# Phase C attention rework: one-row maximum shift, probability high parts taken straight from PSUM, reordered head stacking, and the output low part moved from Pool to Vector

A Trainium2 kernel in raw Bass, reviewed for correctness before it was run.

## The reference

~~~python
import numpy as np
import jax
import jax.numpy as jnp
def _softmax(x, axis=-1):
    return jax.nn.softmax(x, axis=axis)
def _gelu(x):
    return jax.nn.gelu(x, approximate=True)
def _silu(x):
    return jax.nn.silu(x)
def _sigmoid(x):
    return jax.nn.sigmoid(x)
def _layernorm(x, axis=-1, eps=1e-05):
    m = jnp.mean(x, axis=axis, keepdims=True)
    v = jnp.var(x, axis=axis, keepdims=True)
    return (x - m) / jnp.sqrt(v + eps)
def _scatter_add(tgt, idx, src, axis=0):
    return tgt.at[idx].add(src)
def _segment_sum(src, seg, n):
    return jax.ops.segment_sum(src, seg, n)
kernel_name = 'mk_cond_seq_d2_seqx_r2_0f648b'
def setup_inputs(seed: int=0):
    np.random.seed(seed)
    _w = jnp.asarray
    def _rec_inputs():
        import jax
        import jax.numpy as jnp
        _rk = jax.random.key(seed)
        x = 3.843e-05 + 0.9999 * jax.random.normal(jax.random.fold_in(_rk, 1), (8, 512, 512), jnp.float32)
        _lenS = 512 - jax.random.randint(jax.random.fold_in(_rk, 7), (8,), 0, max(1, 512 // 4) + 1, jnp.int32)
        _lenS2 = 512 - jax.random.randint(jax.random.fold_in(_rk, 8), (8,), 0, max(1, 512 // 4) + 1, jnp.int32)
        fside_BxS_0 = 0.0125939 + 0.993166 * jax.random.normal(jax.random.fold_in(_rk, 11), (8, 512), jnp.float32)
        cond_1024 = 0.00516053 + 0.988656 * jax.random.normal(jax.random.fold_in(_rk, 12), (8, 512), jnp.float32)
        return (x, fside_BxS_0, cond_1024)
    x, fside_BxS_0, cond_1024 = _rec_inputs()
    def _L0_cond_setup():
        import jax, jax.numpy as jnp
        import numpy as np
        B, S, D = (8, 512, 512)
        EPS = 1e-05
        def _layernorm(h, g, b):
            mu = jnp.mean(h, axis=-1, keepdims=True)
            var = jnp.mean((h - mu) ** 2, axis=-1, keepdims=True)
            return (h - mu) * jax.lax.rsqrt(var + EPS) * g + b
        key = jax.random.key(seed)
        ks = jax.random.split(key, 16)
        def lin(k, fan_in, fan_out):
            bound = 1.0 / np.sqrt(fan_in)
            k1, k2 = jax.random.split(k)
            W = jax.random.uniform(k1, (fan_in, fan_out), jnp.float32, -bound, bound)
            b = jax.random.uniform(k2, (fan_out,), jnp.float32, -bound, bound)
            return (W, b)
        Wq, bq = lin(ks[0], D, D)
        Wk, bk = lin(ks[1], D, D)
        Wv, bv = lin(ks[2], D, D)
        W1, b1 = lin(ks[3], D, 4 * D)
        W2, b2 = lin(ks[4], 4 * D, D)
        Wc, bc = lin(ks[5], 2 * D, 6 * D)
        return {'x': jax.random.normal(ks[6], (B, S, D), jnp.float32), 't': jax.random.normal(ks[7], (B, D), jnp.float32), 'c': jax.random.normal(ks[8], (B, D), jnp.float32), 'Wq': Wq, 'bq': bq, 'Wk': Wk, 'bk': bk, 'Wv': Wv, 'bv': bv, 'W1': W1, 'b1': b1, 'W2': W2, 'b2': b2, 'Wc': Wc, 'bc': bc, 'ln1_g': jnp.ones((D,), jnp.float32), 'ln1_b': jnp.zeros((D,), jnp.float32), 'ln2_g': jnp.ones((D,), jnp.float32), 'ln2_b': jnp.zeros((D,), jnp.float32)}
    _L0_cond_all = _L0_cond_setup()
    _L0_cond_in = {k: v for k, v in _L0_cond_all.items() if k in ('Wq', 'bq', 'Wk', 'bk', 'Wv', 'bv', 'W1', 'b1', 'W2', 'b2', 'Wc', 'bc', 'ln1_g', 'ln1_b', 'ln2_g', 'ln2_b')}
    del _L0_cond_all
    def _L1_cond_setup():
        import jax, jax.numpy as jnp
        import numpy as np
        DIM = 512
        HEADS = 16
        HEAD_DIM = DIM // HEADS
        MLP = 4 * DIM
        EPS = 1e-05
        def layer_norm(x, g, b):
            mu = jnp.mean(x, axis=-1, keepdims=True)
            var = jnp.var(x, axis=-1, keepdims=True)
            return (x - mu) * jax.lax.rsqrt(var + EPS) * g + b
        def rope_cos_sin(n, d):
            inv_freq = 1.0 / 10000.0 ** (jnp.arange(0, d, 2, dtype=jnp.float32) / d)
            t = jnp.arange(n, dtype=jnp.float32)
            freqs = jnp.outer(t, inv_freq)
            emb = jnp.concatenate([freqs, freqs], -1)
            return (jnp.cos(emb), jnp.sin(emb))
        def rotate_half(x):
            x1, x2 = (x[..., ::2], x[..., 1::2])
            return jnp.concatenate([-x2, x1], axis=-1)
        key = jax.random.key(seed)
        ks = jax.random.split(key, 16)
        B, N = (2, 1024)
        s = lambda fan_in: 1.0 / np.sqrt(fan_in)
        inp = {'x': jax.random.normal(ks[0], (B, N, DIM), jnp.float32), 't_emb': jax.random.normal(ks[1], (B, DIM), jnp.float32), 'norm1_g': jnp.ones((DIM,), jnp.float32), 'norm1_b': jnp.zeros((DIM,), jnp.float32), 'Wq': jax.random.normal(ks[2], (DIM, DIM), jnp.float32) * s(DIM), 'Wk': jax.random.normal(ks[3], (DIM, DIM), jnp.float32) * s(DIM), 'Wv': jax.random.normal(ks[4], (DIM, DIM), jnp.float32) * s(DIM), 'Wo': jax.random.normal(ks[5], (DIM, DIM), jnp.float32) * s(DIM), 'norm2_g': jnp.ones((DIM,), jnp.float32), 'norm2_b': jnp.zeros((DIM,), jnp.float32), 'W1': jax.random.normal(ks[6], (DIM, MLP), jnp.float32) * s(DIM), 'W2': jax.random.normal(ks[7], (MLP, DIM), jnp.float32) * s(MLP), 'ada_W': jax.random.normal(ks[8], (DIM, 6 * DIM), jnp.float32) * s(DIM), 'ada_b': jnp.zeros((6 * DIM,), jnp.float32)}
        return inp
    _L1_cond_all = _L1_cond_setup()
    _L1_cond_in = {k: v for k, v in _L1_cond_all.items() if k in ('norm1_g', 'norm1_b', 'Wq', 'Wk', 'Wv', 'Wo', 'norm2_g', 'norm2_b', 'W1', 'W2', 'ada_W', 'ada_b')}
    del _L1_cond_all
    return {'x': x, 'fside_BxS_0': fside_BxS_0, 'cond_1024': cond_1024, 'L0_cond_Wq': _L0_cond_in['Wq'], 'L0_cond_bq': _L0_cond_in['bq'], 'L0_cond_Wk': _L0_cond_in['Wk'], 'L0_cond_bk': _L0_cond_in['bk'], 'L0_cond_Wv': _L0_cond_in['Wv'], 'L0_cond_bv': _L0_cond_in['bv'], 'L0_cond_W1': _L0_cond_in['W1'], 'L0_cond_b1': _L0_cond_in['b1'], 'L0_cond_W2': _L0_cond_in['W2'], 'L0_cond_b2': _L0_cond_in['b2'], 'L0_cond_Wc': _L0_cond_in['Wc'], 'L0_cond_bc': _L0_cond_in['bc'], 'L0_cond_ln1_g': _L0_cond_in['ln1_g'], 'L0_cond_ln1_b': _L0_cond_in['ln1_b'], 'L0_cond_ln2_g': _L0_cond_in['ln2_g'], 'L0_cond_ln2_b': _L0_cond_in['ln2_b'], 'L1_cond_norm1_g': _L1_cond_in['norm1_g'], 'L1_cond_norm1_b': _L1_cond_in['norm1_b'], 'L1_cond_Wq': _L1_cond_in['Wq'], 'L1_cond_Wk': _L1_cond_in['Wk'], 'L1_cond_Wv': _L1_cond_in['Wv'], 'L1_cond_Wo': _L1_cond_in['Wo'], 'L1_cond_norm2_g': _L1_cond_in['norm2_g'], 'L1_cond_norm2_b': _L1_cond_in['norm2_b'], 'L1_cond_W1': _L1_cond_in['W1'], 'L1_cond_W2': _L1_cond_in['W2'], 'L1_cond_ada_W': _L1_cond_in['ada_W'], 'L1_cond_ada_b': _L1_cond_in['ada_b']}
def reference(x, fside_BxS_0, cond_1024, L0_cond_Wq, L0_cond_bq, L0_cond_Wk, L0_cond_bk, L0_cond_Wv, L0_cond_bv, L0_cond_W1, L0_cond_b1, L0_cond_W2, L0_cond_b2, L0_cond_Wc, L0_cond_bc, L0_cond_ln1_g, L0_cond_ln1_b, L0_cond_ln2_g, L0_cond_ln2_b, L1_cond_norm1_g, L1_cond_norm1_b, L1_cond_Wq, L1_cond_Wk, L1_cond_Wv, L1_cond_Wo, L1_cond_norm2_g, L1_cond_norm2_b, L1_cond_W1, L1_cond_W2, L1_cond_ada_W, L1_cond_ada_b):
    import jax
    import jax.numpy as jnp
    def _L0_cond_ref(x, t, c, Wq, bq, Wk, bk, Wv, bv, W1, b1, W2, b2, Wc, bc, ln1_g, ln1_b, ln2_g, ln2_b):
        import jax, jax.numpy as jnp
        import numpy as np
        B, S, D = (8, 512, 512)
        EPS = 1e-05
        def _layernorm(h, g, b):
            mu = jnp.mean(h, axis=-1, keepdims=True)
            var = jnp.mean((h - mu) ** 2, axis=-1, keepdims=True)
            return (h - mu) * jax.lax.rsqrt(var + EPS) * g + b
        dim = x.shape[-1]
        cond = jnp.concatenate([t, c], axis=-1) @ Wc + bc
        a1, g1, be1, a2, g2, be2 = jnp.split(cond[:, None, :], 6, axis=-1)
        h = _layernorm(x, ln1_g, ln1_b) * (1.0 + g1) + be1
        Q = h @ Wq + bq
        K = h @ Wk + bk
        V = h @ Wv + bv
        scores = jnp.einsum('bsd,btd->bst', Q, K) / jnp.sqrt(jnp.float32(dim))
        attn = jax.nn.softmax(scores, axis=-1) @ V
        x = x + a1 * attn
        h = _layernorm(x, ln2_g, ln2_b) * (1.0 + g2) + be2
        h = jax.nn.gelu(h @ W1 + b1, approximate=False)
        h = jax.nn.gelu(h @ W2 + b2, approximate=False)
        x = x + a2 * h
        return x
    def _L1_cond_ref(x, t_emb, norm1_g, norm1_b, Wq, Wk, Wv, Wo, norm2_g, norm2_b, W1, W2, ada_W, ada_b):
        import jax, jax.numpy as jnp
        import numpy as np
        DIM = 512
        HEADS = 16
        HEAD_DIM = DIM // HEADS
        MLP = 4 * DIM
        EPS = 1e-05
        def layer_norm(x, g, b):
            mu = jnp.mean(x, axis=-1, keepdims=True)
            var = jnp.var(x, axis=-1, keepdims=True)
            return (x - mu) * jax.lax.rsqrt(var + EPS) * g + b
        def rope_cos_sin(n, d):
            inv_freq = 1.0 / 10000.0 ** (jnp.arange(0, d, 2, dtype=jnp.float32) / d)
            t = jnp.arange(n, dtype=jnp.float32)
            freqs = jnp.outer(t, inv_freq)
            emb = jnp.concatenate([freqs, freqs], -1)
            return (jnp.cos(emb), jnp.sin(emb))
        def rotate_half(x):
            x1, x2 = (x[..., ::2], x[..., 1::2])
            return jnp.concatenate([-x2, x1], axis=-1)
        B, N, C = x.shape
        H, D = (HEADS, HEAD_DIM)
        scale = D ** (-0.5)
        mod = jax.nn.silu(t_emb) @ ada_W + ada_b
        shift_msa, scale_msa, gate_msa, shift_mlp, scale_mlp, gate_mlp = jnp.split(mod, 6, axis=-1)
        xn = layer_norm(x, norm1_g, norm1_b) * (1 + scale_msa[:, None, :]) + shift_msa[:, None, :]
        q = (xn @ Wq).reshape(B, N, H, D).transpose(0, 2, 1, 3)
        k = (xn @ Wk).reshape(B, N, H, D).transpose(0, 2, 1, 3)
        v = (xn @ Wv).reshape(B, N, H, D).transpose(0, 2, 1, 3)
        cos, sin = rope_cos_sin(N, D)
        q = q * cos + rotate_half(q) * sin
        k = k * cos + rotate_half(k) * sin
        attn = jnp.einsum('bhnd,bhmd->bhnm', q, k) * scale
        attn = jax.nn.softmax(attn, axis=-1)
        out = jnp.einsum('bhnm,bhmd->bhnd', attn, v)
        out = out.transpose(0, 2, 1, 3).reshape(B, N, C) @ Wo
        x = x + gate_msa[:, None, :] * out
        xn = layer_norm(x, norm2_g, norm2_b) * (1 + scale_mlp[:, None, :]) + shift_mlp[:, None, :]
        mlp = jax.nn.gelu(xn @ W1, approximate=False) @ W2
        x = x + gate_mlp[:, None, :] * mlp
        return x
    x = _L0_cond_ref(x, fside_BxS_0, cond_1024, L0_cond_Wq, L0_cond_bq, L0_cond_Wk, L0_cond_bk, L0_cond_Wv, L0_cond_bv, L0_cond_W1, L0_cond_b1, L0_cond_W2, L0_cond_b2, L0_cond_Wc, L0_cond_bc, L0_cond_ln1_g, L0_cond_ln1_b, L0_cond_ln2_g, L0_cond_ln2_b)
    x = _L1_cond_ref(x, cond_1024, L1_cond_norm1_g, L1_cond_norm1_b, L1_cond_Wq, L1_cond_Wk, L1_cond_Wv, L1_cond_Wo, L1_cond_norm2_g, L1_cond_norm2_b, L1_cond_W1, L1_cond_W2, L1_cond_ada_W, L1_cond_ada_b)
    return x
_drawn_inputs = setup_inputs
def setup_inputs(seed=0):
    import zlib
    import numpy as np
    out = dict(_drawn_inputs(seed))
    spreads = {'L0_cond_ln1_g': (1.0, 0.6),
     'L0_cond_ln1_b': (0.0, 0.1),
     'L0_cond_ln2_g': (1.0, 0.6),
     'L0_cond_ln2_b': (0.0, 0.8),
     'L1_cond_norm1_g': (1.0, 0.2),
     'L1_cond_norm1_b': (0.0, 0.1),
     'L1_cond_norm2_g': (1.0, 0.2),
     'L1_cond_norm2_b': (0.0, 0.1),
     'L1_cond_ada_b': (0.0, 0.1)}
    factors = {'L0_cond_Wq': 3.433,
     'L0_cond_bq': 8.0,
     'L0_cond_Wk': 3.399,
     'L0_cond_bk': 8.0,
     'L0_cond_bv': 3.356,
     'L0_cond_b1': 8.0,
     'L0_cond_b2': 8.0,
     'L0_cond_bc': 5.898}
    for name, (base, spread) in spreads.items():
        noise = np.random.default_rng([zlib.crc32(name.encode()), seed]).standard_normal(out[name].shape)
        drawn = base * np.exp(spread * noise) if base else spread * noise
        out[name] = jnp.asarray(drawn.astype(out[name].dtype))
    for name, factor in factors.items():
        out[name] = (out[name] * factor).astype(out[name].dtype)
    return out
~~~

## The kernel before

This version passed the check below.

Parts that the change does not touch are left out, as marked.

~~~python
from contextlib import ExitStack
import concourse.bass as bass
import numpy as np
from concourse import mybir
F32 = mybir.dt.float32
F32R = mybir.dt.float32r
ACT = mybir.ActivationFunctionType
ALU = mybir.AluOpType
AX = mybir.AxisListType
B, S, D = 8, 512, 512
P = 128
KC = D // P
TT = S // P
FF = 4 * D
FC = FF // P
H = 16
HD = D // H
HG = P // HD
EPS = 1e-5
SCALE0 = float(D) ** -0.5
SCALE1 = float(HD) ** -0.5
PA, PB, PC, PD = range(4)
TURN_TRANSPOSES = [KC, KC, KC + 3 * H, KC]
W_UNITS = [6, FC, 8, FC]
W_FIRST = [0, 6, 6 + FC, 14 + FC]
# ... lines 26 to 29 left out
QKV_BANK = [4, 5, 2, 3]
QKV_FREE = [1, 1, 3, 4]
N_CONST = 21
LN_STEPS = 14
MOD_STEPS = 16
T_ORDER = [(0, 0), (0, 1), (0, 2), (1, 0), (1, 1)]
for _h in range(H):
    T_ORDER += [x for x in ((_h + 2, 0), (_h + 2, 1), (_h + 1, 2)) if x[0] < H]
T_USE = {x: i for i, x in enumerate(T_ORDER)}
def build(nc, a):
    ctx = ExitStack()
    with ctx:
        def sb(name, shape, dt=F32):
            return ctx.enter_context(nc.sbuf_tensor(name, shape, dt))
        def sem(name):
            return ctx.enter_context(nc.semaphore(name))
        R = sb("pe_operands", [P, 40960], F32R)
        W_SLOT = 2048
# ... lines 48 to 50 left out
        XH, XL = r(32768, KC, S), r(34816, KC, S)
        A_W = [[r(W_SLOT * (2 * w + part), KC, D) for part in range(2)] for w in range(3)]
        A_QH, A_QL, A_KH, A_KL, A_VH, A_VL, A_PH, A_PL = [r(12288 + 2048 * i, 4, 512) for i in range(8)]
        SLOT_OF = {PB: [(j + 14) % FC for j in range(FC)], PD: list(range(FC))}
# ... lines 55 to 57 left out
        HH = [r(36864 + 1024 * i, 512) for i in range(4)]
        HL = [r(36864 + 1024 * i + 512, 512) for i in range(4)]
        C_W = [[r(W_SLOT * (2 * w + part), KC, D) for part in range(2)] for w in range(4)]
        VS = r(16384, TT, H * 96)
        VSH = VS.rearrange("p t (h c) -> p t h c", c=96)
        QS = [r(22528 + 384 * i, TT, 96) for i in range(2)]
        KS = [r(23296 + 384 * i, TT, 96) for i in range(2)]
        QT = [r(24064 + 1024 * i, S) for i in range(3)]
        KT = [r(24576 + 1024 * i, S) for i in range(3)]
        PTH = [r(at, TT, S) for at in (27136, 36864)]
        PTL = [r(at, TT, S) for at in (29184, 38912)]
        OTH, OTL = XH, XL
        MM = sb("minus_max_split", [P, 3, TT, 2], F32R)
        ID_R = sb("identity_r", [P, P], F32R)
        F = sb("work", [P, 12288])
        def f(at, *shape):
            ap = F[:, at:at + int(np.prod(shape))]
            return ap if len(shape) == 1 else ap.rearrange("p (a b) -> p a b", b=shape[-1])
        XLN, Y, XRES = f(0, TT, D), f(2048, KC, S), f(4096, TT, D)
        TMP = [f(6144, 512), f(6656, 512)]
        GATE = f(7168, 512)
        A_P = f(7680, TT, S)
        A_VT = [f(9728, 512), f(10240, 512)]
        BV = f(10752, 512)
        HID = [f(7680 + 512 * i, 512) for i in range(4)]
        B2 = f(9728, 512)
        KF, QF = XLN, Y
        PE = [f(7680 + 512 * i, 512) for i in range(TT)]
        OA = [f(9728, 512), f(10240, 512)]
        ROT = [f(10752, 512), f(11264, 512)]
        SLD = [F[64 * (i % 2):64 * (i % 2) + 64, 10752 + 512 * (i // 2):11264 + 512 * (i // 2)] for i in range(4)]
        RC = f(11776, 512)
        STAGE = sb("weight_stage", [P, 2, 1024])
        STAGE_W = [F[:, 4096 * i:4096 * (i + 1)] for i in range(2)]
        GROW, GBIAS = F[0:B, 8192:10240], F[0:B, 10240:12288]
        COND_ROWS = F[0:B, 0:1024]
        VEC_ROWS = F[0:104, 1024:1152]
        ID_F = sb("identity", [P, P])
        MINUS_HALF = sb("minus_half", [P, TT])
        COS, SIN = sb("cos", [P, TT, HD]), sb("sin", [P, TT, HD])
        CT = sb("cond_T", [P, 8, B])
        ST_ = sb("silu_T", [P, 4, B])
        SE = sb("silu_exp", [P, 4, B])
        VEC = sb("vectors_T", [P, 104])
        MOD = sb("mod_T", [P, 4, 4, B])
        LN_SCALE = sb("ln_scale", [P, 4, KC, B])
        LN_SHIFT = sb("ln_shift", [P, 4, KC, B])
        STATS = sb("bn_stats", [P, TT, 6])
        MV = sb("mean_var", [P, TT, 2])
        VEPS, RSTD = sb("var_eps", [P, TT]), sb("rstd", [P, TT])
        MX, NB, SM, RS = sb("row_max", [P, 4]), sb("minus_scaled_max", [P, 4]), sb("row_sum", [P, 4]), sb("row_sum_inv", [P, 4])
        DEN = sb("denominators", [P, 2, HG, S // P])
        DENI = sb("denominators_inv", [P, 2, HG, S // P])
        MX1 = sb("row_max_heads", [P, 3, TT])
        PS = ctx.enter_context(nc.psum_tensor("psum", [P, 8, 512], F32))
        VECQ, VECK, VECB1 = 80, 84, 88
        x_mid = [nc.dram_tensor(f"x_after_{c}", (B, S, D), F32, kind="Internal").ap() for c in "abc"]
        gates_d = nc.dram_tensor("gates", (4, B, D), F32, kind="Internal").ap()
        den_rows, inv_rows = (nc.dram_tensor(x, (2, HG, S), F32, kind="Internal").ap() for x in ("denominator_rows", "inverse_rows"))
# ... lines 117 to 280 left out
        def _(pool):
            pool.memset(ID_F[:], 0.0).then_inc(consts, 1)
            pool.memset(MINUS_HALF[:], -0.5).then_inc(consts, 1)
            pool.wait_ge(consts, 2)
            pool.affine_select(out=ID_F[:], in_=ID_F[:], compare_op=ALU.not_equal, fill=1.0, base=0,
                               pattern=[[-1, P]], channel_multiplier=1).then_inc(consts, 1)
            def rstd(turn):
                pool.wait_ge(ln_v, LN_STEPS * turn + 10)
                pool.tensor_tensor(RSTD[:], VEPS[:], MINUS_HALF[:], ALU.pow).then_inc(ln_rstd, 1)
            def add_residual(phase, n):
                turn = seq(phase, n)
                pool.wait_ge(res_ld, 16 * (turn + 1))
                for t in range(TT):
                    if phase == PB:
                        pool.wait_ge(gate_ld, 16 * (turn + 1))
                        pool.wait_ge(b_gelu, TT * n + t + 1)
                        pool.tensor_tensor(TMP[t % 2], TMP[t % 2], GATE, ALU.mult).then_inc(res_step, 1)
                        pool.wait_ge(res_step, TT * n + t + 1)
                    else:
                        pool.wait_ge(tmp_rdy, TT * (turn) + t + 1)
                    pool.tensor_tensor(XRES[:, t], XRES[:, t], TMP[t % 2], ALU.add).then_inc(res_done, 1)
            rstd(0)
            def plain_body(phase, n, first, last):
                nxt = after(phase, n, last)
                if nxt:
                    rstd(seq(*nxt))
                add_residual(phase, n)
            def c_body(phase, n, first, last):
                for u in range(2 * TT):
                    dst = (QF, KF)[u // TT][:, u % TT]
                    pool.wait_ge(c_evac, 12 * n + u + 1)
                    pool.tensor_tensor(dst, dst, ROT[u % 2], ALU.add).then_inc(c_rope, 1)
                def low(g):
                    pool.wait_ge(c_oh, KC * n + g + 1)
                    pool.tensor_tensor(OTL[:, g], OA[g % 2], OTH[:, g].bitcast(F32), ALU.subtract).then_inc(c_ol, 1)
                for h in range(H):
                    for t in range(TT):
                        hi_done = c_pha if t % 2 == 0 else c_phd
                        pool.wait_ge(hi_done, 32 * n + 2 * h + t // 2 + 1)
                        pool.tensor_tensor(PTL[h % 2][:, t], PE[t], PTH[h % 2][:, t].bitcast(F32), ALU.subtract).then_inc(c_pl, 1)
                    if h in (7, 11, 15):
                        low(h // HG - 1)
                    if h == 14:
                        nxt = after(phase, n, last)
                        if nxt:
                            rstd(seq(*nxt))
                low(KC - 1)
                add_residual(phase, n)
            for phase in range(4):
                over_sequences(pool, c_body if phase == PC else plain_body, phase)
        @block.vector
        def _(dve):
            dve.wait_ge(consts, 3)
            dve.tensor_copy(ID_R[:], ID_F[:]).then_inc(idr_rdy, 1)
            dve.wait_ge(vec_done, 1)
            dve.tensor_copy(CT[:], PS[:, 0, 0:64].rearrange("p (k b) -> p k b", b=B)).then_inc(const_evac, 1)
            dve.tensor_copy(VEC[:], PS[:, 0, 64:168]).then_inc(const_evac, 1)
            dve.wait_ge(const_evac, 2)
            dve.wait_ge(silu_a, 1)
            dve.tensor_scalar(SE[:], SE[:], 1.0, None, ALU.add).then_inc(silu_a, 1)
            dve.wait_ge(silu_a, 2)
            dve.reciprocal(SE[:], SE[:]).then_inc(silu_a, 1)
            dve.wait_ge(silu_a, 3)
            dve.tensor_tensor(ST_[:], CT[:, 4:8], SE[:], ALU.mult).then_inc(const_evac, 1)
            def split_unit(u, dst_hi, dst_lo, w_count):
                slot = u % 2
                dve.wait_ge(w_ld[slot], w_count)
                dve.tensor_copy(dst_hi, STAGE[:, slot, :]).then_inc(w_split, 1)
                dve.wait_ge(w_split, 2 * u + 1)
                dve.tensor_tensor(dst_lo, STAGE[:, slot, :], dst_hi.bitcast(F32), ALU.subtract).then_inc(w_split, 1)
            arrived = []
            count = [0, 0]
# ... lines 353 to 367 left out
            for layer in range(2):
                dve.wait_ge(modw_done, 6 * layer + 6)
                for half in range(2):
# ... lines 371 to 374 left out
                    since(dve, mod_steps, steps)
                    dve.tensor_tensor(dst, src, bias.unsqueeze(2).broadcast_to([P, 8, B]), ALU.add).then_inc(mod_steps, 1)
                    steps += 1
                dve.wait_ge(mod_steps, steps)
                for half in range(2):
# ... lines 380 to 382 left out
                    offset = VEC[:, 52 + 8 * ln:56 + 8 * ln].unsqueeze(2).broadcast_to([P, KC, B])
                    dve.scalar_tensor_tensor(LN_SCALE[:, ln], m_g, 1.0, gain, ALU.add, ALU.mult).then_inc(mod_steps, 1)
                    dve.scalar_tensor_tensor(LN_SHIFT[:, ln], m_g, 1.0, offset, ALU.add, ALU.mult).then_inc(mod_steps, 1)
                    steps += 2
                    dve.wait_ge(mod_steps, steps)
# ... lines 388 to 420 left out
            def a_body(phase, n, first, last):
# ... lines 422 to 435 left out
                for t in range(TT + 1):
# ... lines 437 to 440 left out
                    if t >= 1:
                        dve.wait_ge(a_vhi, TT * n + t)
                        dve.tensor_tensor(A_VL[:, t - 1], A_VT[(t - 1) % 2], A_VH[:, t - 1].bitcast(F32), ALU.subtract).then_inc(a_vlo, 1)
                since(dve, a_exp, TT * n)
                since(dve, a_mx, 8 * n)
                for s in range(TT):
                    dve.wait_ge(a_s, TT * n + s + 1)
                    dve.reduce_max(MX[:, s:s + 1], PS[:, s, :], AX.X).then_inc(a_mx, 1)
                    dve.wait_ge(a_mx, 8 * n + 2 * s + 1)
                    dve.tensor_scalar(NB[:, s:s + 1], MX[:, s:s + 1], -SCALE0, None, ALU.mult).then_inc(a_mx, 1)
                dve.wait_ge(a_exp, TT * n + TT)
                since(dve, tmp_rdy, TT * turn)
                dve.reciprocal(RS[:], SM[:]).then_inc(a_rs, 1)
                for s in range(TT):
                    dve.wait_ge(a_ppa, TT * n + s + 1)
                    dve.tensor_tensor(A_PL[:, s], PS[:, 4 + s % 2, :], A_PH[:, s].bitcast(F32), ALU.subtract).then_inc(a_ppe, 1)
                if last:
                    for j in range(2):
# ... lines 459 to 463 left out
                for s in range(TT):
                    dve.wait_ge(a_pv, TT * n + s + 1)
                    tmp_free(turn, s)
                    dve.scalar_tensor_tensor(TMP[s % 2], PS[:, s, :], RS[:, s:s + 1], GATE, ALU.mult, ALU.mult).then_inc(tmp_rdy, 1)
            def mlp_body(phase, n, first, last):
                turn = seq(phase, n)
                nxt = after(phase, n, last)
                for j in range(FC):
                    if first and j + 2 < FC:
                        if j == 0:
                            dve.wait_ge(*((a_pv, TT * B) if phase == PB else (c_wo, TT * B)))
                        split_chunk(phase, j + 2)
                    dve.wait_ge(m_hi[phase], FC * n + j + 1)
                    dve.tensor_tensor(HL[j % 4], HID[j % 4], HH[j % 4].bitcast(F32), ALU.subtract).then_inc(m_lo[phase], 1)
                    if j == 7 and nxt:
                        ln_stats(seq(*nxt))
# ... lines 480 to 493 left out
                for t in range(TT):
# ... lines 495 to 497 left out
                    else:
                        dve.tensor_tensor(TMP[t % 2], PS[:, t, :], GATE, ALU.mult).then_inc(tmp_rdy, 1)
            def c_body(phase, n, first, last):
                turn = seq(phase, n)
                nxt = after(phase, n, last)
                if first:
                    dve.wait_ge(const_ld, 16 * N_CONST)
                    dve.wait_ge(m_down[PB], FC * B)
                    for i in range(3):
                        dve.memset(KT[i][96:98].bitcast(F32), 1.0).then_inc(c_ones, 1)
                    for t in range(TT):
                        dve.memset(VSH[:, t, :, HD:64].bitcast(F32), 1.0).then_inc(c_ones, 1)
                since(dve, c_on, KC * n)
                for u in range(2 * TT):
                    t = u % TT
                    dst = (QF, KF)[u // TT][:, t].rearrange("p (h d) -> p h d", d=HD)
                    src = PS[:, QKV_BANK[t], :].rearrange("p (h d) -> p h d", d=HD)
                    rot = ROT[u % 2].rearrange("p (h d) -> p h d", d=HD)
                    dve.wait_ge(c_qkv, 12 * n + u + 1)
                    since(dve, c_rope, 8 * n + u - 1)
                    if u == 0:
                        since(dve, c_oadd, H * n)
                    dve.tensor_tensor(dst, src, COS[:, t].unsqueeze(1).broadcast_to([P, H, HD]), ALU.mult).then_inc(c_rot, 1)
                    dve.tensor_tensor(rot[:, :, 0:HD // 2], src[:, :, 1::2],
                                      SIN[:, t, 0:HD // 2].unsqueeze(1).broadcast_to([P, H, HD // 2]), ALU.mult).then_inc(c_rot, 1)
                    dve.wait_ge(c_rot, 16 * n + 2 * u + 2)
                    dve.tensor_tensor(rot[:, :, HD // 2:HD], src[:, :, 0::2],
                                      SIN[:, t, HD // 2:HD].unsqueeze(1).broadcast_to([P, H, HD // 2]), ALU.mult).then_inc(c_evac, 1)
                def stack(h):
                    i = h % 2
                    dve.wait_ge(t_done, transposes_c(n, h - 2, 1))
                    cols = slice(h * HD, (h + 1) * HD)
                    for x, (src, st, hi2, lo) in enumerate(((QF, QS[i], slice(0, 2), slice(64, 96)), (KF, KS[i], slice(0, 3, 2), slice(32, 64)))):
                        out = st.rearrange("p t (c d) -> p t c d", d=HD)[:, :, hi2, :]
                        dve.tensor_copy(out, src[:, :, cols].unsqueeze(2).broadcast_to([P, TT, 2, HD])).then_inc(c_stack, 1)
                        dve.wait_ge(c_stack, 4 * (H * n + h) + 2 * x + 1)
                        dve.tensor_tensor(st[:, :, lo], src[:, :, cols], st[:, :, 0:HD].bitcast(F32), ALU.subtract).then_inc(c_stack, 1)
                def maximum(h, s):
                    if s == 0:
                        since(dve, c_mm, 2 * (H * n + max(h - 2, 0)))
                    e = TT * h + s
                    dve.wait_ge(c_s, 64 * n + e + 1)
                    dve.reduce_max(MX1[:, h % 3, s:s + 1], PS[:, e % 2, :], AX.X).then_inc(c_max, 1)
                def minus_max(h):
                    dve.wait_ge(c_max, 64 * n + TT * h + TT)
                    dve.wait_ge(t_done, transposes_c(n, h - 3, 2))
                    dve.tensor_scalar(MM[:, h % 3, :, 0], MX1[:, h % 3], -1.0, None, ALU.mult).then_inc(c_mm, 1)
                    dve.wait_ge(c_mm, 2 * (H * n + h) + 1)
                    dve.scalar_tensor_tensor(MM[:, h % 3, :, 1], MX1[:, h % 3], -1.0, MM[:, h % 3, :, 0].bitcast(F32),
                                             ALU.mult, ALU.subtract).then_inc(c_mm, 1)
                def sum_head(h):
                    g, q = h // HG, h % HG
                    if q == 0:
                        since(dve, c_ol, KC * n + g - 1)
                    dve.wait_ge(c_ocp, H * n + h + 1)
                    dve.tensor_tensor(OA[g % 2][HD * q:HD * (q + 1)], PS[64:96, 5, :], SLD[h % 4][0:HD], ALU.add).then_inc(c_oadd, 1)
                def invert(g):
                    dve.wait_ge(c_dencp, 16 * (KC * n + g + 1))
                    since(dve, c_denst, 16 * (KC * n + g - 1))
                    dve.reciprocal(DENI[:, g % 2], DEN[:, g % 2]).then_inc(c_deni, 1)
                def normalise(g):
                    dve.wait_ge(c_rcld, 64 * (KC * n + g + 1))
                    dve.wait_ge(c_oadd, H * n + HG * (g + 1))
                    dve.tensor_tensor(OA[g % 2], OA[g % 2], RC, ALU.mult).then_inc(c_on, 1)
                def v_low(t):
                    dve.wait_ge(c_vhi, TT * n + t + 1)
                    dve.tensor_tensor(VSH[:, t, :, 0:HD], PS[:, QKV_BANK[t], :].rearrange("p (h d) -> p h d", d=HD),
                                      VSH[:, t, :, 64:96].bitcast(F32), ALU.subtract).then_inc(c_evac, 1)
                def prob_hi(h, t):
                    dve.wait_ge(c_exp, 64 * n + TT * h + t + 1)
                    if t == 1:
                        since(dve, c_o, H * n + h - 1)
                    dve.tensor_copy(PTH[h % 2][:, t], PE[t]).then_inc(c_phd, 1)
                dve.wait_ge(c_rope, 8 * n + 8)
                stack(0)
# ... lines 573 to 586 left out
                for h in range(H + 2):
# ... lines 588 to 591 left out
                    if h < H:
                        prob_hi(h, 1)
                    if h + 2 < H:
                        maximum(h + 2, 0)
                        maximum(h + 2, 1)
                    if h in (6, 10, 14):
                        invert((h - 6) // HG)
                    if h in (7, 11, 15):
                        normalise((h - 7) // HG)
                    if h < H:
                        prob_hi(h, 3)
                    if h + 2 < H:
                        maximum(h + 2, 2)
                        maximum(h + 2, 3)
                    if h + 2 < H:
                        minus_max(h + 2)
                    if h == 14 and nxt:
                        ln_stats(seq(*nxt))
                    if h == 16 and nxt:
                        ln_norm(seq(*nxt))
                invert(KC - 1)
                if last:
                    for j in range(2):
                        split_chunk(PD, j)
                normalise(KC - 1)
                if nxt:
                    split_x(seq(*nxt))
                dve.wait_ge(gate_ld, 16 * (turn + 1))
                for t in range(TT):
                    dve.wait_ge(c_wo, TT * n + t + 1)
                    tmp_free(turn, t)
                    dve.tensor_tensor(TMP[t % 2], PS[:, t, :], GATE, ALU.mult).then_inc(tmp_rdy, 1)
            for phase in range(4):
                over_sequences(dve, (a_body, mlp_body, c_body, mlp_body)[phase], phase)
        @block.scalar
        def _(act):
            act.wait_ge(const_evac, 1)
            act.activation(SE[:], CT[:, 4:8], ACT.Exp, scale=-1.0).then_inc(silu_a, 1)
            def evacuate_y(phase, n):
                turn = seq(phase, n)
                since(act, xl_rdy, KC * turn)
                for k in range(KC):
                    act.wait_ge(t_done, transposes_before(phase, n) - KC + k + 1)
                    act.activation(Y[:, k], PS[:, 6 + k % 2, :], ACT.Identity,
                                   scale=LN_SCALE[:, phase, k, bass.ds(n, 1)], bias=LN_SHIFT[:, phase, k, bass.ds(n, 1)]).then_inc(y_rdy, 1)
            def split_x(phase, n, prev):
                turn = seq(phase, n)
                for k in range(KC):
                    if prev:
                        operand_free(act, *prev, k)
                    act.wait_ge(y_rdy, KC * turn + k + 1)
                    act.activation(XH[:, k], Y[:, k], ACT.Identity).then_inc(xh_rdy, 1)
            act.wait_ge(mod_steps, MOD_STEPS)
            evacuate_y(PA, 0)
            split_x(PA, 0, None)
            def a_body(phase, n, first, last):
                nxt = after(phase, n, last)
                since(act, a_s, TT * n)
                for u in range(2 * KC):
                    hi, vec = ((A_QH, VECQ), (A_KH, VECK))[u // KC]
                    k = u % KC
                    act.wait_ge(a_qkv, 12 * n + u + 1)
                    act.activation(hi[:, k], PS[:, u % 4, :], ACT.Identity, bias=VEC[:, vec + k:vec + k + 1]).then_inc(a_qkh, 1)
                since(act, a_pv, TT * n)
                for t in range(TT):
                    act.wait_ge(a_evac, 12 * n + 8 + t + 1)
                    act.activation(A_VH[:, t], A_VT[t % 2], ACT.Identity).then_inc(a_vhi, 1)
                if nxt:
                    evacuate_y(*nxt)
# ... lines 661 to 665 left out
                for s in range(TT):
                    act.wait_ge(a_pp, TT * n + s + 1)
                    act.activation(A_PH[:, s], PS[:, 4 + s % 2, :], ACT.Identity).then_inc(a_ppa, 1)
                if nxt:
                    split_x(*nxt, (phase, n))
            def mlp_body(phase, n, first, last):
                nxt = after(phase, n, last)
                for j in range(FC):
# ... lines 674 to 680 left out
                    since(act, m_down[phase], FC * n + j - 3)
                    act.activation(HH[j % 4], HID[j % 4], ACT.Identity).then_inc(m_hi[phase], 1)
                    if j == 10 and nxt:
                        evacuate_y(*nxt)
# ... lines 685 to 690 left out
            def c_body(phase, n, first, last):
# ... lines 692 to 695 left out
                def v_hi(t):
                    act.wait_ge(c_qkv, 12 * n + 8 + t + 1)
                    act.activation(VSH[:, t, :, 64:96], PS[:, QKV_BANK[t], :].rearrange("p (h d) -> p h d", d=HD), ACT.Identity).then_inc(c_vhi, 1)
                def evacuate(h, what, rows, dst):
                    act.wait_ge(t_done, transposes_c(n, h, what))
                    act.activation(dst, PS[0:rows, 6 + T_USE[h, what] % 2, :], ACT.Identity).then_inc(t_evac, 1)
                def evacuate_q(h):
                    since(act, c_st, 64 * n + TT * max(h - 2, 0))
                    evacuate(h, 0, 96, QT[h % 3][0:96])
                def evacuate_k(h):
                    evacuate(h, 1, 96, KT[h % 3][0:96])
                def evacuate_m(h):
                    evacuate(h, 2, 2, QT[h % 3][96:98])
                def copy_out(h):
                    act.wait_ge(c_o, H * n + h + 1)
                    since(act, c_oadd, H * n + h - 3)
                    since(act, c_den[h % HG], 16 * (KC * n + h // HG))
                    if h == 0:
                        act.wait_ge(c_rope, 8 * n + 8)
                    act.activation(SLD[h % 4], PS[0:64, 5, :], ACT.Identity).then_inc(c_ocp, 1)
                def normalised_hi(g):
                    act.wait_ge(c_on, KC * n + g + 1)
                    act.activation(OTH[:, g], OA[g % 2], ACT.Identity).then_inc(c_oh, 1)
                def exponential(h, t):
                    e = TT * h + t
                    act.wait_ge(c_st, 64 * n + e + 1)
                    since(act, c_pl, 64 * n + e - 3)
                    if h == 0 and t == 0 and first:
                        act.wait_ge(m_lo[PB], FC * B)
                    act.activation(PE[t], PS[:, 2 + e % 3, :], ACT.Exp, scale=SCALE1).then_inc(c_exp, 1)
                def prob_hi(h, t):
                    act.wait_ge(c_exp, 64 * n + TT * h + t + 1)
                    if t == 0:
                        since(act, c_o, H * n + h - 1)
                    act.activation(PTH[h % 2][:, t], PE[t], ACT.Identity).then_inc(c_pha, 1)
                v_hi(0)
                v_hi(1)
                evacuate_q(0)
                evacuate_k(0)
                v_hi(2)
                v_hi(3)
                evacuate_m(0)
                evacuate_q(1)
                evacuate_k(1)
                for h in range(H + 2):
                    if h >= 2:
                        copy_out(h - 2)
                    if h + 2 < H:
                        evacuate_q(h + 2)
                    if h < H:
                        exponential(h, 0)
                    if h + 2 < H:
                        evacuate_k(h + 2)
                    if h < H:
                        exponential(h, 1)
                        prob_hi(h, 0)
                        exponential(h, 2)
                        exponential(h, 3)
                    if h + 1 < H:
                        evacuate_m(h + 1)
                    if h < H:
                        prob_hi(h, 2)
                    if h in (7, 11, 15):
                        normalised_hi((h - 7) // HG)
                if nxt:
                    evacuate_y(*nxt)
                normalised_hi(KC - 1)
                if nxt:
                    split_x(*nxt, (phase, n))
            for phase in range(4):
                over_sequences(act, (a_body, mlp_body, c_body, mlp_body)[phase], phase)
        @block.tensor
        def _(pe):
# ... lines 769 to 780 left out
            for blk in range(12):
# ... lines 782 to 792 left out
                else:
                    at = [x for x in range(6) if x not in ((0, 3), (2, 5))[layer]].index(v)
                    for fc in range(KC):
                        o = PS[:, 1 + layer, 32 * at + B * fc:32 * at + B * fc + B]
                        for k in range(kn):
                            mm = pe.matmul(o, w[:, k, P * fc:P * fc + P], c[:, k, :], start=k == 0, stop=k == kn - 1)
                mm.then_inc(modw_done, 1)
            def transpose_x(phase, n):
                turn = seq(phase, n)
                pe.wait_ge(ln_v, LN_STEPS * (turn + 1))
                for k in range(KC):
                    since(pe, y_rdy, KC * turn + k - 1)
                    for t in range(TT):
                        mm = pe.transpose(PS[:, 6 + k % 2, P * t:P * t + P], XLN[:, t, P * k:P * k + P], ID_F[:])
                    mm.then_inc(t_done, 1)
            pe.wait_ge(gate_evac, 4)
            transpose_x(PA, 0)
            def a_body(phase, n, first, last):
# ... lines 811 to 814 left out
                for u in range(2 * KC):
# ... lines 816 to 821 left out
                    for k in range(KC):
# ... lines 823 to 825 left out
                        mm = product(PS[:, u % 4, :], (wh[:, k, cols], wl[:, k, cols]), (XH[:, k], XL[:, k]), k == 0, k == KC - 1)
                    mm.then_inc(a_qkv, 1)
                for t in range(TT):
                    pe.wait_ge(a_evac, 12 * n + 8 + t - 3)
                    wh, wl = A_W[2]
                    for k in range(KC):
                        cols = slice(P * t, P * t + P)
                        mm = product(PS[:, t, :], (XH[:, k, cols], XL[:, k, cols]), (wh[:, k], wl[:, k]), k == 0, k == KC - 1)
                    mm.then_inc(a_qkv, 1)
                for s in range(TT):
                    pe.wait_ge(a_evac, 12 * n + 8 + s + 1)
# ... lines 837 to 842 left out
                def transpose_p(s):
                    pe.wait_ge(a_exp, TT * n + s + 1)
                    since(pe, a_ppe, TT * n + s - 1)
                    for t in range(TT):
                        mm = pe.transpose(PS[:, 4 + s % 2, P * t:P * t + P], A_P[:, s, P * t:P * t + P], ID_F[:])
                    mm.then_inc(a_pp, 1)
                def attend(s):
                    pe.wait_ge(a_ppe, TT * n + s + 1)
                    if s == 0:
                        pe.wait_ge(a_vlo, TT * n + TT)
                    for t in range(TT):
                        cols = slice(P * t, P * t + P)
                        mm = product(PS[:, s, :], (A_PH[:, s, cols], A_PL[:, s, cols]), (A_VH[:, t], A_VL[:, t]), t == 0, t == TT - 1)
                    mm.then_inc(a_pv, 1)
                transpose_p(0)
                transpose_p(1)
# ... lines 859 to 862 left out
            def mlp_body(phase, n, first, last):
                turn = seq(phase, n)
                nxt = after(phase, n, last)
                def up(j):
                    if first:
                        pe.wait_ge(w_split, 2 * (W_FIRST[phase] + j + 1))
                        if j < 2:
                            pe.wait_ge(*((a_ppe, TT * B) if phase == PB else (c_oadd, H * B)))
                    since(pe, m_gelu[phase], FC * n + j - 1)
                    (wh, wl), _ = w_chunk(phase, j)
                    for k in range(KC):
                        if j == 0:
                            pe.wait_ge(xl_rdy, KC * turn + k + 1)
                        mm = product(PS[:, 4 + j % 2, :], (wh[:, k], wl[:, k]), (XH[:, k], XL[:, k]), k == 0, k == KC - 1)
                    mm.then_inc(m_up[phase], 1)
                def down(j):
                    pe.wait_ge(m_lo[phase], FC * n + j + 1)
                    _, w = w_chunk(phase, j)
                    for t in range(TT):
# ... lines 882 to 884 left out
                        mm = product(PS[:, t, :], (HH[j % 4][:, cols], HL[j % 4][:, cols]), w, j == 0, j == FC - 1)
                    mm.then_inc(m_down[phase], 1)
                up(0)
                for j in range(FC):
# ... lines 889 to 893 left out
            def c_body(phase, n, first, last):
# ... lines 895 to 898 left out
                def project(u):
# ... lines 900 to 907 left out
                    for k in range(KC):
# ... lines 909 to 911 left out
                        mm = product(PS[:, QKV_BANK[t], :], (XH[:, k, cols], XL[:, k, cols]), (wh[:, k], wl[:, k]), k == 0, k == KC - 1)
                    mm.then_inc(c_qkv, 1)
                def transpose_bank(h, what):
                    use = T_USE[h, what]
                    if use < 2:
                        since(pe, y_rdy, KC * (turn + 1))
                    else:
                        pe.wait_ge(t_evac, 48 * n + use - 1)
                    return PS[:, 6 + use % 2, :].bitcast(F32R)
                def transpose_qk(h, what):
                    bank = transpose_bank(h, what)
                    pe.wait_ge(c_stack, 4 * (H * n + h) + 2 * what + 2)
                    st = (QS, KS)[what][h % 2]
                    for t in range(TT):
                        mm = pe.transpose(bank[0:96, P * t:P * t + P], st[:, t], ID_R[:])
                    mm.then_inc(t_done, 1)
                def transpose_m(h):
                    bank = transpose_bank(h, 2)
                    pe.wait_ge(c_mm, 2 * (H * n + h) + 2)
                    for t in range(TT):
                        mm = pe.transpose(bank[0:2, P * t:P * t + P], MM[:, h % 3, t], ID_R[:])
                    mm.then_inc(t_done, 1)
                def scores(h, s):
                    e = TT * h + s
                    if s == 0:
                        pe.wait_ge(t_evac, 48 * n + T_USE[h, 1] + 1)
                    if e < 2:
                        pe.wait_ge(tmp_rdy, TT * turn)
                    else:
                        pe.wait_ge(c_max, 64 * n + e - 1)
                    pe.matmul(PS[:, e % 2, :], QT[h % 3][0:96, P * s:P * s + P], KT[h % 3][0:96], start=True, stop=True).then_inc(c_s, 1)
                def scores_t(h, t):
                    e = TT * h + t
                    if t == 0:
                        pe.wait_ge(t_evac, 48 * n + T_USE[h, 2] + 1)
                    if e == 0:
                        pe.wait_ge(c_evac, 12 * n + 12)
                    since(pe, c_exp, 64 * n + max(e - 2, 0))
                    pe.matmul(PS[:, 2 + e % 3, :], KT[h % 3][0:98, P * t:P * t + P], QT[h % 3][0:98], start=True, stop=True).then_inc(c_st, 1)
                def attend(h, t):
                    if t == 0:
                        since(pe, c_oadd, H * n + h)
                    pe.wait_ge(c_pl, 64 * n + TT * h + t + 1)
                    v = VS[:, t, 96 * h:96 * h + 96]
                    pe.matmul(PS[0:96, 5, :], v, PTH[h % 2][:, t], start=t == 0, stop=False)
                    mm = pe.matmul(PS[0:96, 5, :], v, PTL[h % 2][:, t], start=False, stop=t == TT - 1)
                    if t == TT - 1:
                        mm.then_inc(c_o, 1)
                for u in range(10):
                    project(u)
                if first:
                    pe.wait_ge(c_ones, 7)
                transpose_qk(0, 0)
                transpose_qk(0, 1)
# ... lines 966 to 1004 left out
                if nxt:
                    pe.wait_ge(t_evac, 48 * n + 48)
                    transpose_x(*nxt)
                pe.wait_ge(c_exp, 64 * n + 64)
                pe.wait_ge(c_max, 64 * n + 64)
                wh, wl = C_W[3]
                for k in range(KC):
                    pe.wait_ge(c_ol, KC * n + k + 1)
                    for t in range(TT):
                        cols = slice(P * t, P * t + P)
                        mm = product(PS[:, t, :], (OTH[:, k, cols], OTL[:, k, cols]), (wh[:, k], wl[:, k]), k == 0, k == KC - 1)
                        if k == KC - 1:
                            mm.then_inc(c_wo, 1)
                        elif t == TT - 1:
                            mm.then_inc(c_wok, 1)
            for phase in range(4):
                over_sequences(pe, (a_body, mlp_body, c_body, mlp_body)[phase], phase)
_INS = {
# ... lines 1023 to 1036 left out
def kernel(**inputs):
# ... lines 1038 to 1042 left out
    a = {n[3:]: nc.dram_tensor(n, v.shape, F32, kind="ExternalInput").ap() for n, v in arrays.items()}
    a["out"] = nc.dram_tensor("out_x", (B, S, D), F32, kind="ExternalOutput").ap()
# ... lines 1045 to 1048 left out
~~~

## The change

The change shortens the per-head work of the 16-head attention phase. The softmax shift becomes a single float32r row, because any shift shared by numerator and denominator cancels. ScalarE writes the even key tiles' high parts with a second Exp directly from PSUM, so it no longer waits on its own result. The two stacking copies are issued before their subtractions to hide the same-engine wait, and the output's low part moves to VectorE to unload Pool.

~~~diff
--- before.py
+++ after.py
@@ -66,9 +66,9 @@
         KT = [r(24576 + 1024 * i, S) for i in range(3)]
         PTH = [r(at, TT, S) for at in (27136, 36864)]
         PTL = [r(at, TT, S) for at in (29184, 38912)]
         OTH, OTL = XH, XL
-        MM = sb("minus_max_split", [P, 3, TT, 2], F32R)
+        MM = sb("minus_max_r", [P, 3, TT], F32R)
         ID_R = sb("identity_r", [P, P], F32R)
         F = sb("work", [P, 12288])
         def f(at, *shape):
             ap = F[:, at:at + int(np.prod(shape))]
@@ -309,23 +309,19 @@
                 for u in range(2 * TT):
                     dst = (QF, KF)[u // TT][:, u % TT]
                     pool.wait_ge(c_evac, 12 * n + u + 1)
                     pool.tensor_tensor(dst, dst, ROT[u % 2], ALU.add).then_inc(c_rope, 1)
-                def low(g):
-                    pool.wait_ge(c_oh, KC * n + g + 1)
-                    pool.tensor_tensor(OTL[:, g], OA[g % 2], OTH[:, g].bitcast(F32), ALU.subtract).then_inc(c_ol, 1)
                 for h in range(H):
                     for t in range(TT):
-                        hi_done = c_pha if t % 2 == 0 else c_phd
-                        pool.wait_ge(hi_done, 32 * n + 2 * h + t // 2 + 1)
+                        if t % 2 == 0:
+                            pool.wait_ge(c_exp, 64 * n + TT * h + t + 1)
+                        else:
+                            pool.wait_ge(c_phd, 32 * n + 2 * h + t // 2 + 1)
                         pool.tensor_tensor(PTL[h % 2][:, t], PE[t], PTH[h % 2][:, t].bitcast(F32), ALU.subtract).then_inc(c_pl, 1)
-                    if h in (7, 11, 15):
-                        low(h // HG - 1)
                     if h == 14:
                         nxt = after(phase, n, last)
                         if nxt:
                             rstd(seq(*nxt))
-                low(KC - 1)
                 add_residual(phase, n)
             for phase in range(4):
                 over_sequences(pool, c_body if phase == PC else plain_body, phase)
         @block.vector
@@ -503,9 +499,9 @@
                 if first:
                     dve.wait_ge(const_ld, 16 * N_CONST)
                     dve.wait_ge(m_down[PB], FC * B)
                     for i in range(3):
-                        dve.memset(KT[i][96:98].bitcast(F32), 1.0).then_inc(c_ones, 1)
+                        dve.memset(KT[i][96:97].bitcast(F32), 1.0).then_inc(c_ones, 1)
                     for t in range(TT):
                         dve.memset(VSH[:, t, :, HD:64].bitcast(F32), 1.0).then_inc(c_ones, 1)
                 since(dve, c_on, KC * n)
                 for u in range(2 * TT):
@@ -526,26 +522,25 @@
                 def stack(h):
                     i = h % 2
                     dve.wait_ge(t_done, transposes_c(n, h - 2, 1))
                     cols = slice(h * HD, (h + 1) * HD)
-                    for x, (src, st, hi2, lo) in enumerate(((QF, QS[i], slice(0, 2), slice(64, 96)), (KF, KS[i], slice(0, 3, 2), slice(32, 64)))):
+                    halves = ((QF, QS[i], slice(0, 2), slice(64, 96)), (KF, KS[i], slice(0, 3, 2), slice(32, 64)))
+                    for src, st, hi2, _ in halves:
                         out = st.rearrange("p t (c d) -> p t c d", d=HD)[:, :, hi2, :]
                         dve.tensor_copy(out, src[:, :, cols].unsqueeze(2).broadcast_to([P, TT, 2, HD])).then_inc(c_stack, 1)
-                        dve.wait_ge(c_stack, 4 * (H * n + h) + 2 * x + 1)
+                    for x, (src, st, _, lo) in enumerate(halves):
+                        dve.wait_ge(c_stack, 4 * (H * n + h) + x + 1)
                         dve.tensor_tensor(st[:, :, lo], src[:, :, cols], st[:, :, 0:HD].bitcast(F32), ALU.subtract).then_inc(c_stack, 1)
                 def maximum(h, s):
                     if s == 0:
-                        since(dve, c_mm, 2 * (H * n + max(h - 2, 0)))
+                        since(dve, c_mm, H * n + max(h - 2, 0))
                     e = TT * h + s
                     dve.wait_ge(c_s, 64 * n + e + 1)
                     dve.reduce_max(MX1[:, h % 3, s:s + 1], PS[:, e % 2, :], AX.X).then_inc(c_max, 1)
                 def minus_max(h):
                     dve.wait_ge(c_max, 64 * n + TT * h + TT)
                     dve.wait_ge(t_done, transposes_c(n, h - 3, 2))
-                    dve.tensor_scalar(MM[:, h % 3, :, 0], MX1[:, h % 3], -1.0, None, ALU.mult).then_inc(c_mm, 1)
-                    dve.wait_ge(c_mm, 2 * (H * n + h) + 1)
-                    dve.scalar_tensor_tensor(MM[:, h % 3, :, 1], MX1[:, h % 3], -1.0, MM[:, h % 3, :, 0].bitcast(F32),
-                                             ALU.mult, ALU.subtract).then_inc(c_mm, 1)
+                    dve.tensor_scalar(MM[:, h % 3], MX1[:, h % 3], -1.0, None, ALU.mult).then_inc(c_mm, 1)
                 def sum_head(h):
                     g, q = h // HG, h % HG
                     if q == 0:
                         since(dve, c_ol, KC * n + g - 1)
@@ -558,8 +553,11 @@
                 def normalise(g):
                     dve.wait_ge(c_rcld, 64 * (KC * n + g + 1))
                     dve.wait_ge(c_oadd, H * n + HG * (g + 1))
                     dve.tensor_tensor(OA[g % 2], OA[g % 2], RC, ALU.mult).then_inc(c_on, 1)
+                def low(g):
+                    dve.wait_ge(c_oh, KC * n + g + 1)
+                    dve.tensor_tensor(OTL[:, g], OA[g % 2], OTH[:, g].bitcast(F32), ALU.subtract).then_inc(c_ol, 1)
                 def v_low(t):
                     dve.wait_ge(c_vhi, TT * n + t + 1)
                     dve.tensor_tensor(VSH[:, t, :, 0:HD], PS[:, QKV_BANK[t], :].rearrange("p (h d) -> p h d", d=HD),
                                       VSH[:, t, :, 64:96].bitcast(F32), ALU.subtract).then_inc(c_evac, 1)
@@ -597,8 +595,10 @@
                     if h in (6, 10, 14):
                         invert((h - 6) // HG)
                     if h in (7, 11, 15):
                         normalise((h - 7) // HG)
+                    if h in (8, 12, 16):
+                        low((h - 8) // HG)
                     if h < H:
                         prob_hi(h, 3)
                     if h + 2 < H:
                         maximum(h + 2, 2)
@@ -613,8 +613,9 @@
                 if last:
                     for j in range(2):
                         split_chunk(PD, j)
                 normalise(KC - 1)
+                low(KC - 1)
                 if nxt:
                     split_x(seq(*nxt))
                 dve.wait_ge(gate_ld, 16 * (turn + 1))
                 for t in range(TT):
@@ -704,9 +705,9 @@
                     evacuate(h, 0, 96, QT[h % 3][0:96])
                 def evacuate_k(h):
                     evacuate(h, 1, 96, KT[h % 3][0:96])
                 def evacuate_m(h):
-                    evacuate(h, 2, 2, QT[h % 3][96:98])
+                    evacuate(h, 2, 1, QT[h % 3][96:97])
                 def copy_out(h):
                     act.wait_ge(c_o, H * n + h + 1)
                     since(act, c_oadd, H * n + h - 3)
                     since(act, c_den[h % HG], 16 * (KC * n + h // HG))
@@ -721,14 +722,13 @@
                     act.wait_ge(c_st, 64 * n + e + 1)
                     since(act, c_pl, 64 * n + e - 3)
                     if h == 0 and t == 0 and first:
                         act.wait_ge(m_lo[PB], FC * B)
-                    act.activation(PE[t], PS[:, 2 + e % 3, :], ACT.Exp, scale=SCALE1).then_inc(c_exp, 1)
-                def prob_hi(h, t):
-                    act.wait_ge(c_exp, 64 * n + TT * h + t + 1)
                     if t == 0:
                         since(act, c_o, H * n + h - 1)
-                    act.activation(PTH[h % 2][:, t], PE[t], ACT.Identity).then_inc(c_pha, 1)
+                    if t % 2 == 0:
+                        act.activation(PTH[h % 2][:, t], PS[:, 2 + e % 3, :], ACT.Exp, scale=SCALE1).then_inc(c_pha, 1)
+                    act.activation(PE[t], PS[:, 2 + e % 3, :], ACT.Exp, scale=SCALE1).then_inc(c_exp, 1)
                 v_hi(0)
                 v_hi(1)
                 evacuate_q(0)
                 evacuate_k(0)
@@ -747,15 +747,12 @@
                     if h + 2 < H:
                         evacuate_k(h + 2)
                     if h < H:
                         exponential(h, 1)
-                        prob_hi(h, 0)
                         exponential(h, 2)
                         exponential(h, 3)
                     if h + 1 < H:
                         evacuate_m(h + 1)
-                    if h < H:
-                        prob_hi(h, 2)
                     if h in (7, 11, 15):
                         normalised_hi((h - 7) // HG)
                 if nxt:
                     evacuate_y(*nxt)
@@ -919,18 +916,18 @@
                         pe.wait_ge(t_evac, 48 * n + use - 1)
                     return PS[:, 6 + use % 2, :].bitcast(F32R)
                 def transpose_qk(h, what):
                     bank = transpose_bank(h, what)
-                    pe.wait_ge(c_stack, 4 * (H * n + h) + 2 * what + 2)
+                    pe.wait_ge(c_stack, 4 * (H * n + h) + what + 3)
                     st = (QS, KS)[what][h % 2]
                     for t in range(TT):
                         mm = pe.transpose(bank[0:96, P * t:P * t + P], st[:, t], ID_R[:])
                     mm.then_inc(t_done, 1)
                 def transpose_m(h):
                     bank = transpose_bank(h, 2)
-                    pe.wait_ge(c_mm, 2 * (H * n + h) + 2)
+                    pe.wait_ge(c_mm, H * n + h + 1)
                     for t in range(TT):
-                        mm = pe.transpose(bank[0:2, P * t:P * t + P], MM[:, h % 3, t], ID_R[:])
+                        mm = pe.transpose(bank[0:1, P * t:P * t + P], MM[:, h % 3, t:t + 1], ID_R[:])
                     mm.then_inc(t_done, 1)
                 def scores(h, s):
                     e = TT * h + s
                     if s == 0:
@@ -946,9 +943,9 @@
                         pe.wait_ge(t_evac, 48 * n + T_USE[h, 2] + 1)
                     if e == 0:
                         pe.wait_ge(c_evac, 12 * n + 12)
                     since(pe, c_exp, 64 * n + max(e - 2, 0))
-                    pe.matmul(PS[:, 2 + e % 3, :], KT[h % 3][0:98, P * t:P * t + P], QT[h % 3][0:98], start=True, stop=True).then_inc(c_st, 1)
+                    pe.matmul(PS[:, 2 + e % 3, :], KT[h % 3][0:97, P * t:P * t + P], QT[h % 3][0:97], start=True, stop=True).then_inc(c_st, 1)
                 def attend(h, t):
                     if t == 0:
                         since(pe, c_oadd, H * n + h)
                     pe.wait_ge(c_pl, 64 * n + TT * h + t + 1)
~~~

## The check

The check is the build for the chip, then a run in the instruction-level simulator with its race detector on. The run must end, and the outputs must be finite and agree with the reference within bounds. The ways it can end:

A. it passes
B. a data race: two accesses to the same memory (SBUF, PSUM or DRAM) that nothing orders, a PSUM bank conflict among them
C. a semaphore race: a wait that different increments can meet, or an increment or clear that is not ordered with a wait and can change what the wait sees
D. deadlock or hang: instructions wait on each other for ever, whether the build finds the cycle, the simulator stops, or the run times out
E. NaN or inf turns up in an output or on the way
F. wrong values: finite, but they differ from the reference by more than the check allows
G. a read of memory that was never written or still holds another tile's data, or an access out of bounds
H. the build refuses the kernel: no space, an operand or instruction that the hardware rules do not allow, or a check of the builder such as low-precision accumulation
I. the chip stops the program with an error

## The review, before the run

**Probability tiles (highest risk).** For even `t`, ScalarE now issues Exp into `PTH` (`c_pha`), then Exp into `PE[t]` (`c_exp`). Both read bank `2 + e % 3`.
- Pool reads both results but waits only on `c_exp`. TensorE reuses the bank after `since(pe, c_exp, 64 * n + max(e - 2, 0))`.
- `c_pha` therefore has no visible waiter, and everything rests on the later ScalarE instruction finishing after the earlier one.
- The Trainium skill's PSUM page says ScalarE is strict FIFO and that attached increments fire at completion. The `PTH` write comes first, so `c_exp` covers it.
- The old code already leaned on in-order completion within VectorE. TensorE's wait at `+2` on `c_stack` was taken while the K copy's increment could be in flight.
- A contrary hint is `dve.wait_ge(c_rot, 16 * n + 2 * u + 2)`, which could exist only to make `c_evac` cover earlier writes. The author also keeps redundant waits elsewhere, such as `since(dve, c_oadd, H * n)`.

**Reuse of `PTH`, `PTL` and `PE`.**
- `since(act, c_o, H * n + h - 1)` precedes the first `PTH` write of a head, so attend(h-2) is done.
- Pool's `PTL` write inherits that order through `c_exp`.
- `since(act, c_pl, 64 * n + e - 3)` means Pool has finished tile (h-1, t), so `PE[t]` is free.
- On first use, `c_st` and `m_lo[PB]` order ScalarE after phase B's readers.

**Earlier `c_o` wait.** It adds no cycle for h ≥ 2, because `copy_out(h - 2)` already waited for the same count at the top of that trip. For h = 0 and 1, the previous sequence's last `copy_out` calls covered it.

**Maximum row.**
- `c_mm` now rises once per head. TensorE waits for `H * n + h + 1`.
- Reuse of `MX1` waits for `H * n + max(h - 2, 0)`, which is head h-3 done. `MM` reuse waits on `t_done`.
- Shapes agree: `MM[:, h % 3]` is [P, 4], the transpose takes [P, 1] to [1, 128], evacuation writes row 96, the ones row is 96:97, and the matmul uses 97 rows. No unwritten row is read.
- A one-column float32r stationary operand is new. The moving identity still has 128 columns, and nothing shown forbids it.

**Stack.** Increments run copy Q, copy K, sub Q, sub K. VectorE's own waits are +1 and +2, and TensorE's are `what + 3`, giving +3 and +4. The single `t_done` wait for (h-2, 1) frees both `QS` and `KS`, since transpose (h-2, 0) comes earlier.

**Output low part.**
- `low(g)` runs on VectorE at h = 8, 12, 16 and after the last normalise.
- It waits on `c_oh`, which follows ScalarE's `c_on` wait. This also orders VectorE's own in-place write of `OA`.
- `sum_head` for group 2 needs `c_ol >= KC*n + 1`. With its usual place two trips after the head, that is trip 10, after `low(0)` at trip 8.
- At trip 8 VectorE waits for ScalarE's end of trip 7. That needs `evacuate_m(8)`, fed by `minus_max(8)` from VectorE trip 6, and `c_on` from trip 7. There is no cycle.
- At the end, ScalarE's `evacuate_y` needs `ln_norm` from trip 16, already issued. `low(KC - 1)` precedes `split_x`, which needs TensorE's output product, so TensorE is fed. `c_ol` still rises four times per sequence.

**Numerics.** Rounding the maximum shifts every key of one query alike. The denominator comes from the ones columns of `VS` with the same `PTH + PTL`, so the shift cancels. `PTL` still holds the exact Exp minus its rounded copy.

**Least trust:** Pool's `pool.wait_ge(c_exp, ...)` standing in for `c_pha`, and the matching PSUM reuse. The one-column float32r transpose comes next.

A 77%, B 9%, C 2%, D 3%, E 0.5%, F 2%, G 0.5%, H 5.5%, I 0.5%

Forecast: A

## The result

The version passed the check.

## Which parts matter

Each of these was run through the same check:

- the change without its part at lines 923 to 950 (from `pe.wait_ge(c_stack, 4 * (H * n + h) + 2 * what + 2)`) of the kernel before: was refused by the build ("AssertionError: matmul output partition dimension mismatch: expected 1 (lhsT free dimension), but got 2 /   line 1018, in _: over_sequences(pe, (a_body, mlp_body, c_body, mlp_body)[phase], phase) /   line 166, in over_sequences: body(phase, 0, True, False)")

## Why

**Two Exps on one bank.** For even `t`, ScalarE writes `PTH` (increment `c_pha`) and then `PE[t]` (increment `c_exp`), both from bank `2 + e % 3`. Nothing visible waits on `c_pha` any more. Pool waits with `pool.wait_ge(c_exp, 64 * n + TT * h + t + 1)`, and TensorE reuses the bank after `since(pe, c_exp, 64 * n + max(e - 2, 0))`, which is the count reached at tile e-3, the bank's last user.

Both waits were enough in the check: the `PTH` Exp comes first in ScalarE's program. The Trainium skill's PSUM page calls the ScalarE queue strict FIFO, with attached increments firing on completion. The race detector raised nothing. With the two Exps swapped, `c_exp` could rise before the `PTH` write and before the bank's second read, which would leave Pool, and could leave TensorE, unordered against them (not run).

**Reuse of the probability tiles.** `since(act, c_o, H * n + h - 1)` now stands before the first `PTH` write of a head, so attend(h-2), the last reader of `PTH[h % 2]`, is done. Pool's `PTL` write inherits that order through `c_exp`. `since(act, c_pl, 64 * n + e - 3)` covers Pool's read of `PE[t]` one head earlier.

**Single maximum row.** `c_mm` falls from two increments per head to one, and both visible waits follow: `H * n + max(h - 2, 0)` and `H * n + h + 1`. The shapes shrink together: ones row `96:97`, evacuation of one row, matmul over `0:97`.

The run without the part at lines 923 to 950 kept the old `bank[0:2, ...]`. The build refused it: "expected 1 (lhsT free dimension), but got 2". So the `MM` slice is the stationary operand and that part is needed. The run stopped at the shape and shows nothing about order. The old wait `2 * (H * n + h) + 2` would also have failed: for n = 0 and h = 15 it asks for 32 where the sequence gives 16 (not run).

The values hold because `QT` row 96 times a row of ones adds one number per query to every key. Its rounding cancels between numerator and the denominator from the ones columns of `VS`. `PTL` is computed from the stored `PTH`, so the pair still sums to the Exp, up to the rounding of `PTL` itself.

**Stack.** Increments now run copy Q, copy K, subtract Q, subtract K. TensorE waits for +3 and +4. The old +2 for Q would be met by the two copies alone, before the Q subtraction (not run).

**Low part on VectorE.** `low(g)` waits on `c_oh`, which ScalarE raises after `c_on`. In code order, `low(0)` stands in VectorE's trip 8 and ScalarE's `normalised_hi(0)` at the end of its trip 7. That trip's `evacuate_m(8)` needs `minus_max(8)`, issued in VectorE's trip 6, so no cycle forms through that wait.

`sum_head(8)` waits for the `c_ol` of group 0 on the same engine. A `low(0)` placed after it would make VectorE wait for itself (not run). The call of `sum_head` lies in left-out lines.

At the end, `low(KC - 1)` stands before `split_x`. `OTL` is `XL`, which TensorE's output product reads only after `c_ol`.

**Not settled.** No run isolates the double Exp, the stack order or the move of `low`. Whether the change is faster is not shown.

## On a chip

The pass leaves open whether, on silicon, completion of the `PE[t]` Exp always means that the preceding `PTH` Exp has landed its writes and finished its PSUM reads. The Trainium skill's ScalarE page says back-to-back ACTIVATEs overlap by about 93 ns, and its PSUM page gives a strict FIFO queue without spelling out completion order for ScalarE. No chip run is shown.

## The review in hindsight

The forecast was right. The deciding step was the one on the probability tiles: "The `PTH` write comes first, so `c_exp` covers it." It found that `c_pha` had lost its visible waiter, listed both users that now depend on `c_exp` (Pool's read and TensorE's bank reuse), and closed both with ScalarE's program order.

It also named the one-column float32r transpose as new and found nothing against it. The build accepted it, and the refused run confirms that `MM` is the stationary operand whose free size sets the output rows.

The step on group 2 rests on `sum_head` standing two trips after its head. The review marked this as the usual place, and the call itself is left out.

The aside that a wait on `c_rot` "could exist only to make `c_evac` cover earlier writes" was a guess. It did not move the result.

## What to carry to other kernels

When a wait moves from one semaphore to another on the same producing engine, check that the covered instruction stands before the signalling one and what says that the two complete in that order, and list every user of what the covered instruction reads and writes, bank reuse included. When increments per trip change in number or order, recompute every wait on that semaphore with numbers. When an operand loses a row, follow it through the fill, transpose, evacuation and matmul: the refused run shows the build stopping at the stale transpose shape, and does not show that every stale shape is refused.
